# A change to a kernel

A Trainium2 kernel in raw Bass. Each change is traced through the code before it is run; then its result is given, and at the end why.

## The inputs

The reference program's inputs, by name, type and shape:

~~~text
x: float32 [1, 64, 512]
ctx_4096: float32 [1, 6272, 512]
mask_BxSxS2_ff0: float32 [1, 64, 6272]
L0_xattn_wq: float32 [512, 4096]
L0_xattn_wk: float32 [512, 1024]
L0_xattn_wv: float32 [512, 1024]
L0_xattn_wo: float32 [4096, 512]
L0_attn_w1: float32 [512, 512]
L0_attn_w2: float32 [512, 512]
L0_attn_b2: float32 [512]
L0_attn_sparse_mask: float32 [512, 512]
L0_ffn_W_res: float32 [16, 512]
L0_ffn_W_pre: float32 [4, 512]
L0_ffn_W_post: float32 [4, 512]
L0_ffn_H_res_base: float32 [4, 4]
L0_ffn_H_pre_base: float32 [4]
L0_ffn_H_post_base: float32 [4]
L0_ffn_gate: float32 [1]
L0_ffn_W_branch: float32 [128, 128]
~~~

## The kernel

This version passes the check below. Parts that the changes do not touch are left out, as marked.

~~~python
from contextlib import ExitStack
import concourse.bass as bass
from concourse import mybir
F32 = mybir.dt.float32
F32R = mybir.dt.float32r
F16 = mybir.dt.float16
ALU = mybir.AluOpType
ACT = mybir.ActivationFunctionType
AX_X = mybir.AxisListType.X
P = 128
D = 512
DC = D // P
TOK = 64
KEYS = 6272
HQ, HKV, DH = 32, 8, 128
HALF = DH // 2
KT = 7
BK = KT * P
NB = KEYS // BK
HB = BK // 2
UNITS = HKV // 2
QC = HQ // HKV * TOK
VPIECES = 4
SCALE = float(DH) ** -0.5
EPS = 1e-5
RMS_EPS = 1.1920929e-07
NS = 4
SINK = 50
INV_TAU = 10.0
SPREAD_MAX = 57.0
SUM_SCALE = 2.0 ** -41
SPREAD_FLOOR = 80.0
assert NB * BK == KEYS and UNITS == 4
def v_tiles(p):
    return range(2 * p, min(2 * p + 2, KT))
PT_TILES = (range(0, 4), range(4, KT))
LIFT = 32768.0
SC = 2 * DH
STAGED = [p for k in range(HKV) for p in (("wv" if k % 2 else "wk", k // 2), ("wq", 2 * k), ("wq", 2 * k + 1))]
def place_of(n):
    return n if n < 6 else 6 + (n - 6) % 3
def turn_of(n):
    return 1 if n < 6 else (n - 6) // 3 + 1
def halves():
    return slice(0, D // 2), slice(D // 2, D)
def need(eng, sem, value):
    if isinstance(value, int) and value <= 0:
        return
    eng.wait_ge(sem, value)
def perceiver(nc, A):
    with ExitStack() as ctx:
        def sb(name, shape, dt=F32):
            return ctx.enter_context(nc.sbuf_tensor(name, shape, dt))
        def ps(name, shape):
            return ctx.enter_context(nc.psum_tensor(name, shape, F32))
        def sem(name):
            return ctx.enter_context(nc.semaphore(name))
        base = -(-nc.sbuf_base // 32) * 32
        at = [base]
        def region(nbytes):
            here = at[0]
            at[0] += nbytes
            return here
        def place(name, shape, dt, where):
            return nc.alloc_sbuf_tensor_at(name, shape, dt, offset=where)
        R_WK_HI, R_WK_LO, R_WV_HI, R_WV_LO = (region(4 * DC * HKV * DH) for _ in range(4))
        R_CT_HI, R_CT_LO = (region(4 * DC * BK) for _ in range(2))
        R_V = region(4 * 2 * KT * 2 * DH)
        R_S = region(4 * 2 * BK)
        R_PLANES = region(2 * 2 * 2 * BK)
        R_TURNED = region(2 * 2 * KT * QC)
        R_PT = region(4 * 2 * KT * QC)
        R_KT = region(4 * 2 * 2 * BK)
        R_QT = region(4 * 2 * HQ * TOK)
        R_ROPE = region(4 * (3 * BK + 4 * HB))
        R_ACC = region(4 * HKV * QC)
        R_RAW = region(4 * KT * DC * P)
        arena = sb("arena", [P, (at[0] - base) // 4 + 16])
        assert arena is not None
        wk_hi = place("wk_hi", [P, DC, HKV * DH], F32R, R_WK_HI)
        wk_lo = place("wk_lo", [P, DC, HKV * DH], F32R, R_WK_LO)
        wv_hi = place("wv_hi", [P, DC, HKV * DH], F32R, R_WV_HI)
        wv_lo = place("wv_lo", [P, DC, HKV * DH], F32R, R_WV_LO)
        ct_hi = place("ct_hi", [P, DC, BK], F32R, R_CT_HI)
        ct_lo = place("ct_lo", [P, DC, BK], F32R, R_CT_LO)
        v_hi = place("v_hi", [P, KT, 2 * DH], F32R, R_V)
        v_lo = place("v_lo", [P, KT, 2 * DH], F32R, R_V + 4 * KT * 2 * DH)
        scores = place("scores", [P, 2, BK], F32, R_S)
        planes = place("planes", [P, 2, 2, BK], F16, R_PLANES)
        turned = place("turned", [P, 2, 2, KT, P], F16, R_TURNED)
        pt_hi = place("pt_hi", [P, KT, QC], F32R, R_PT)
        pt_lo = place("pt_lo", [P, KT, QC], F32R, R_PT + 4 * KT * QC)
        acc = place("acc", [P, HKV, QC], F32, R_ACC)
        ctx_raw = place("ctx_raw", [P, KT, DC, P], F32, R_RAW)
        STAGE_AT = [R_V, R_V + 4096, R_V + 8192, R_PT, R_PT + 4096, R_PT + 8192, R_RAW, R_RAW + 4096, R_RAW + 8192]
        stage = [place(f"stage{i}", [P, DC, SC], F32, a) for i, a in enumerate(STAGE_AT)]
        wk_f = [place("wk_f_hi", [P, DC, HKV * DH], F32, R_WK_HI), place("wk_f_lo", [P, DC, HKV * DH], F32, R_WK_LO)]
        w1_sb, w2t_sb = (w[:, :, 0:D] for w in wk_f)
        smask_sb, mixw = (w[:, :, D:2 * D] for w in wk_f)
        def both(name, shape, where):
            return place(name, shape, F32, where), place(name + "_lo", shape, F32R, where)
        WO_FIRST = [0, 4, 7, 11, 18, 25, 29, 32]
        WO_PARTS = len(WO_FIRST) - 1
        wo_early = both("wo_early", [P, 7, D], R_RAW)
        wo_wv = both("wo_wv", [P, DC, 2, D], R_WV_HI)
        wo_ct = both("wo_ct", [P, 7, D], R_CT_HI)
        wo_kt = both("wo_kt", [P, 7, D], R_KT)
        wo_rope = both("wo_rope", [P, 4, D], R_ROPE)
        wo_wk = both("wo_wk", [P, DC, 2, D], R_WK_HI)
        wo_raw, wo_lo = ([early[:, 0:4, :], early[:, 4:7, :], wv[:, :, 1, :], ct[:, :, :], kt[:, :, :], rope[:, :, :],
                          wk[:, 0:3, 1, :]]
                         for early, wv, ct, kt, rope, wk in zip(wo_early, wo_wv, wo_ct, wo_kt, wo_rope, wo_wk))
        wo_hi_wv = [place("wo_hi_wv0", [P, DC, 2, D], F32R, R_WV_HI), place("wo_hi_wv1", [P, DC, 2, D], F32R, R_WV_LO)]
        wo_hi_wk = [place("wo_hi_wk0", [P, DC, 2, D], F32R, R_WK_HI), place("wo_hi_wk1", [P, DC, 2, D], F32R, R_WK_LO)]
        wo_hi = [wo_hi_wv[0][:, :, 0, :], wo_hi_wv[1][:, 0:3, 0, :], wo_hi_wv[1][:, :, 1, :],
                 place("wo_hi_ct", [P, 7, D], F32R, R_CT_LO)[:, :, :], place("wo_hi_qt", [P, 7, D], F32R, R_QT)[:, :, :],
                 wo_hi_wk[0][:, :, 0, :], wo_hi_wk[1][:, 0:3, 0, :]]
        ACC2_AT = [R_ACC - 8192 + 2048 * k for k in range(4)] + [R_WV_LO + 3 * 4096, R_QT + 7 * 2048, R_ACC, R_ACC + 2048]
        acc2 = [place(f"acc2_{k}", [P, 4, 2, TOK], F32R, at) for k, at in enumerate(ACC2_AT)]
        assert R_CT_LO == R_CT_HI + 4 * 7 * D and R_ACC - 4 * HKV * QC >= R_ROPE + 4 * 4 * D
        kt_hi = place("kt_hi", [P, 2, BK], F32R, R_KT)
        kt_lo = place("kt_lo", [P, 2, BK], F32R, R_KT + 4 * 2 * BK)
        qt_hi = place("qt_hi", [P, HQ * TOK], F32R, R_QT)
        qt_lo = place("qt_lo", [P, HQ * TOK], F32R, R_QT + 4 * HQ * TOK)
        mask_sb, cos_sb, sin_sb = (place(name, [P, BK], F32, R_ROPE + 4 * k * BK)
                                   for k, name in enumerate(("mask_sb", "cos_sb", "sin_sb")))
        rc = place("rc", [P, 2, HB], F32, R_ROPE + 4 * 3 * BK)
        rs = place("rs", [P, 2, HB], F32, R_ROPE + 4 * (3 * BK + 2 * HB))
        rq = sb("rq", [P, QC])
        rqs = sb("rqs", [P, QC])
        ident = sb("ident", [P, P])
        x_sb = sb("x_sb", [P, D])
        xnT = sb("xnT", [P, DC, TOK])
        qtab = sb("qtab", [P, 2, TOK])
        bnst = sb("bnst", [TOK, 2, 6])
        mv = sb("mv", [TOK, 4])
        n_run = sb("n_run", [P, 2, 16])
# ... lines 138 to 181 left out
        p_kv = [ps(f"p_kv{i}", [P, 512]) for i in range(4)]
        p_o = ps("p_o", [P, 512])
        p_f = ps("p_f", [P, 512])
        x_loaded = sem("x_loaded")
        ident_loaded = sem("ident_loaded")
        qtab_loaded = sem("qtab_loaded")
        tail_loaded = sem("tail_loaded")
        stage_loaded = [sem(f"stage_loaded{i}") for i in range(len(STAGE_AT))]
        ctx_loaded = [sem(f"ctx_loaded{t}") for t in range(KT)]
        rope_loaded = sem("rope_loaded")
        mask_loaded = sem("mask_loaded")
        w12_loaded = sem("w12_loaded")
        smask_loaded = sem("smask_loaded")
        wo_loaded = [sem(f"wo_loaded{i}") for i in range(WO_PARTS)]
        wo_hi_ready = [sem(f"wo_hi_ready{i}") for i in range(WO_PARTS)]
        wo_lo_ready = [sem(f"wo_lo_ready{i}") for i in range(WO_PARTS)]
        acc_hi_ready = sem("acc_hi_ready")
        acc_lo_ready = sem("acc_lo_ready")
        w_hi_ready = sem("w_hi_ready")
        w_lo_ready = sem("w_lo_ready")
        ctx_hi_ready = sem("ctx_hi_ready")
        ctx_lo_ready = sem("ctx_lo_ready")
        q_projected = sem("q_projected")
        q_products = sem("q_products")
        q_rotated = sem("q_rotated")
        q_hi_ready = sem("q_hi_ready")
        q_lo_ready = sem("q_lo_ready")
        k_projected = sem("k_projected")
        v_projected = sem("v_projected")
        k_products = sem("k_products")
        k_rotated = sem("k_rotated")
        k_hi_ready = sem("k_hi_ready")
        k_lo_ready = sem("k_lo_ready")
        v_hi_ready = sem("v_hi_ready")
        v_lo_ready = sem("v_lo_ready")
        scores_ready = sem("scores_ready")
        scores_masked = sem("scores_masked")
        factor_ready = sem("factor_ready")
        probs_ready = sem("probs_ready")
        sums_kept = sem("sums_kept")
        plane_hi_ready = sem("plane_hi_ready")
        planes_ready = sem("planes_ready")
        hi_turned = [sem(f"hi_turned{i}") for i in range(2)]
        lo_turned = [sem(f"lo_turned{i}") for i in range(2)]
        b2_loaded = sem("b2_loaded")
        pt_hi_ready = sem("pt_hi_ready")
        pt_lo_ready = sem("pt_lo_ready")
        pv_done = sem("pv_done")
        factor_spread = sem("factor_spread")
        acc_scaled = sem("acc_scaled")
        acc_added = sem("acc_added")
        acc_cleared = sem("acc_cleared")
        dve_step = sem("dve_step")
        act_step = sem("act_step")
        pool_step = sem("pool_step")
        pe_step = sem("pe_step")
        out_stored = sem("out_stored")
        sk_shifted = sem("sk_shifted")
        sk_exp = sem("sk_exp")
        sk_summed = sem("sk_summed")
        sk_ln = sem("sk_ln")
        sk_state = sem("sk_state")
        sk_linear = sem("sk_linear")
        sk_cleared = sem("sk_cleared")
        kz_ready = sem("kz_ready")
        inv_spread = sem("inv_spread")
        acc_normal = sem("acc_normal")
        PE_XNT = 1
        PE_Y, PE_X1T, PE_Z, PE_XNT3, PE_LOGITS, PE_WIDE, PE_XPT, PE_BR, PE_BASE, PE_OUT = 6, 7, 8, 10, 11, 12, 13, 14, 15, 16
        DVE_VAR, DVE_XN, DVE_XNT = 6, 7, 8
        DVE_MIX = DVE_XNT
        DVE_LINV = DVE_MIX + 2 + 1
        DVE_MIXED = DVE_LINV + 2
        DVE_VAR2, DVE_XN2, DVE_XNT2 = DVE_MIXED + 6, DVE_MIXED + 7, DVE_MIXED + 8
        DVE_Z = DVE_XNT2 + 1
        DVE_VAR3, DVE_XF = DVE_Z + 1 + 6, DVE_Z + 1 + 7
        DVE_SQ, DVE_XNT3, DVE_MS = DVE_XF + 1, DVE_XF + 2, DVE_XF + 3
        DVE_GATE = DVE_MS + 3
        DVE_LG = DVE_GATE + 1
        DVE_SHIFT = DVE_LG + 3
        DVE_SPREAD = DVE_SHIFT + 1
        DVE_HP = DVE_SPREAD + 3
        DVE_FLAG = DVE_HP + 2
        DVE_HG = DVE_FLAG + 1
        DVE_END = DVE_HG + 3 * NS
        ACT_GELU, ACT_GATE, ACT_K, ACT_HP, ACT_GX, ACT_PRE, ACT_XPT, ACT_POST, ACT_YBR, ACT_RES, ACT_END = 1, 3, 4, 5, 6, 7, 8, 9, 10, 11, 12
        POOL_RSTD1, POOL_RSTD2, POOL_RSTD3, POOL_RRMS = 2, 3, 4, 5
        block = ctx.enter_context(nc.Block())
        @block.sync
        def _(sp):
            def load_stage(n):
                kind, i = STAGED[n]
                k, r = divmod(n, 3)
                if 6 <= n < 9:
                    sp.wait_ge(ctx_hi_ready, KT)
                    sp.wait_ge(ctx_lo_ready, KT)
                elif n >= 9 and r == 0:
                    sp.wait_ge(w_hi_ready, k)
# ... lines 280 to 285 left out
            def load_rope(b):
                need(sp, k_products, 16 * b)
                sp.dma_start(cos_sb[:, :], A["cosT"][:, bass.ds(b * BK, BK)]).then_inc(rope_loaded, 16)
                sp.dma_start(sin_sb[:, :], A["sinT"][:, bass.ds(b * BK, BK)]).then_inc(rope_loaded, 16)
            def load_ctx(b, t):
                need(sp, ctx_hi_ready, KT * (b - 1) + t + 1)
                need(sp, ctx_lo_ready, KT * (b - 1) + t + 1)
                sp.dma_start(ctx_raw[:, t, :, :],
                             A["ctxT"][:, bass.ds(b * BK + t * P, P)].rearrange("(c p) n -> p c n", p=P)
                             ).then_inc(ctx_loaded[t], 16)
            def turn_probs(h, i):
                for plane, written, read, done in ((0, plane_hi_ready, pt_hi_ready, hi_turned),
                                                   (1, planes_ready, pt_lo_ready, lo_turned)):
                    sp.wait_ge(written, 2 * h + i + 1)
                    need(sp, read, 2 * (h - 1) + i + 1)
                    sp.dma_start_transpose(turned[:, i, plane, :, :], planes[:, i, plane, :]).then_inc(done[i], 16)
            def load_mask(b):
                need(sp, scores_masked, 16 * b)
                for h in range(2):
                    sp.dma_start(mask_sb[h * TOK:(h + 1) * TOK, :], A["mask"][:, bass.ds(b * BK, BK)]
                                 ).then_inc(mask_loaded, 16)
# ... lines 307 to 313 left out
            load_rope(0)
            for t in range(4, KT):
                load_ctx(0, t)
            sp.dma_start(qtab[:, :, :], A["qrope"]).then_inc(qtab_loaded, 16)
# ... lines 318 to 327 left out
            for h in range(HKV):
# ... lines 329 to 337 left out
                if h == HKV - 3:
                    sp.wait_ge(w_hi_ready, HKV)
                    sp.wait_ge(w_lo_ready, HKV)
                    sp.wait_ge(q_projected, 2 * HKV)
                    for t in range(KT):
                        load_ctx(1, t)
            def sp_block(b):
                for h in range(HKV):
                    if h == HKV - 2:
                        load_rope(b + 1)
                    if h == HKV - 1:
                        load_mask(b + 1)
                    for i in range(2):
                        turn_probs(HKV * b + h, i)
                    for t in range(2 * h, min(2 * h + 2, KT)):
                        load_ctx(b + 1, t)
            for b in range(1, NB - 1):
                sp_block(b)
            def load_wo(i):
                a, z = WO_FIRST[i], WO_FIRST[i + 1]
                sp.dma_start(wo_raw[i], A["wo"][a * P:z * P, :].rearrange("(h p) n -> p h n", p=P)
                             ).then_inc(wo_loaded[i], 16)
            sp.wait_ge(ctx_hi_ready, KT * NB)
            sp.wait_ge(ctx_lo_ready, KT * NB)
            for h in range(HKV):
                if h == HKV - 1:
# ... lines 364 to 392 left out
            sp.wait_ge(out_stored, 16)
        def split_matmul(out, w_hi, w_lo, x_hi, x_lo, start, stop):
            nc.tensor.matmul(out, w_hi, x_hi, start=start, stop=False)
            nc.tensor.matmul(out, w_hi, x_lo, start=False, stop=False)
            return nc.tensor.matmul(out, w_lo, x_hi, start=False, stop=stop)
        def pe_project_k(pe, b, g, i):
            u = UNITS * b + g
            head, half = 2 * g + i // 2, i % 2
            need(pe, v_lo_ready, 4 * (u - 1) + i + 1)
            if i < 2 and g == 0:
                tiles = KT * b + (i + 1) * KT // 2 + 1 - i
                pe.wait_ge(ctx_hi_ready, tiles)
                pe.wait_ge(ctx_lo_ready, tiles)
# ... lines 406 to 408 left out
            for c in range(DC):
                w = slice(head * DH, (head + 1) * DH)
                last = split_matmul(p_kv[i][:, 0:HB], wk_hi[:, c, w], wk_lo[:, c, w],
                                    ct_hi[:, c, cols], ct_lo[:, c, cols], c == 0, c == DC - 1)
            last.then_inc(k_projected, 1)
        def pe_project_v(pe, b, g, i):
            u = UNITS * b + g
            pe.wait_ge(k_products, 4 * u + i + 1)
            if i == 0 and isinstance(b, int) and b == 0:
                pe.wait_ge(w_lo_ready, 2 * g + 2)
            for j, t in enumerate(v_tiles(i)):
                for c in range(DC):
                    k = slice(t * P, (t + 1) * P)
                    w = slice(g * 2 * DH, (g + 1) * 2 * DH)
                    last = split_matmul(p_kv[i][:, j * 2 * DH:(j + 1) * 2 * DH], ct_hi[:, c, k], ct_lo[:, c, k],
                                        wv_hi[:, c, w], wv_lo[:, c, w], c == 0, c == DC - 1)
            last.then_inc(v_projected, 1)
        def pe_project_q(pe, k):
            need(pe, q_products, k)
            for r in range(2):
                n = 3 * k + 1 + r
                pe.wait_ge(stage_loaded[place_of(n)], 16 * turn_of(n))
                for j in range(2):
                    for c in range(DC):
                        last = nc.tensor.matmul(p_f[:, QC + (2 * r + j) * TOK:QC + (2 * r + j + 1) * TOK],
                                                stage[place_of(n)][:, c, j * DH:(j + 1) * DH], xnT[:, c, :],
                                                start=(c == 0), stop=(c == DC - 1))
                last.then_inc(q_projected, 1)
        def pe_scores(pe, b, g, s, i):
            u = UNITS * b + g
            h = 2 * u + s
            if i == 0:
                pe.wait_ge(k_lo_ready, 4 * u + 2 * s + 2)
                if isinstance(b, int) and b == 0:
                    pe.wait_ge(q_lo_ready, 2 * g + s + 1)
            need(pe, scores_masked, 2 * h + i)
            q = slice((2 * g + s) * QC + i * P, (2 * g + s) * QC + (i + 1) * P)
            for f in range(2):
                k = slice(f * HB, (f + 1) * HB)
                last = split_matmul(p_s[:, f, 0:HB], qt_hi[:, q], qt_lo[:, q], kt_hi[:, s, k], kt_lo[:, s, k], True, True)
            last.then_inc(scores_ready, 1)
        def pe_spread(pe, h, s, g, src):
            for i in range(2):
                col = 2 * (2 * g + s) + i
                last = nc.tensor.transpose(p_f[:, i * P:(i + 1) * P], src[:, col:col + 1].to_broadcast([P, P]), ident[:, :])
            last.then_inc(factor_spread, 1)
        def pe_pv(pe, h, s, p, v_count):
            if p == 0:
                pe.wait_ge(pt_hi_ready, 2 * h + 2)
                pe.wait_ge(pt_lo_ready, 2 * h + 2)
                need(pe, acc_added, h)
            pe.wait_ge(v_lo_ready, v_count + 2 * p + 2)
            for t in PT_TILES[p]:
                w = slice(s * DH, (s + 1) * DH)
                last = split_matmul(p_o[:, 0:QC], v_hi[:, t, w], v_lo[:, t, w], pt_hi[:, t, :], pt_lo[:, t, :],
                                    t == 0, t == KT - 1)
            last.then_inc(pv_done, 1)
        def pe_slot(pe, b, g, s, prev=True, last=False):
            u = UNITS * b + g
            h = 2 * u + s
            pg, psn = (g, 0) if s else ((g - 1) % UNITS, 1)
            v_count = 4 * u if s else 4 * (u - 1)
            def fill(i):
                if s == 0:
                    pe_project_v(pe, b, g, i)
                elif g < UNITS - 1:
                    pe_project_k(pe, b, g + 1, i)
                elif not last:
                    pe_project_k(pe, b + 1, 0, i)
                else:
                    pe_mix(pe, i)
            if prev:
                pe.wait_ge(factor_ready, 2 * h)
                need(pe, acc_scaled, h - 1)
                if b == 0:
                    pe.wait_ge(q_products, min(h + 2, HKV))
                pe_spread(pe, h - 1, psn, pg, fac)
            pe_scores(pe, b, g, s, 0)
            fill(0)
            if b == 0 and h + 2 < HKV:
                need(pe, acc_scaled, h)
                pe_project_q(pe, h + 2)
            pe_scores(pe, b, g, s, 1)
            if s == 1:
                fill(1)
            if prev:
                pe_pv(pe, h - 1, psn, 0, v_count)
            fill(1 + s)
            if prev:
                pe_pv(pe, h - 1, psn, 1, v_count)
            for i in range(2 + s, VPIECES):
                if last and (g, s, i) == (UNITS - 1, 1, VPIECES - 1):
                    for k in range(2):
                        pe_inverse(pe, k)
                fill(i)
        def pe_inverse(pe, k):
            if k < 2:
                pe.wait_ge(dve_step, DVE_LINV)
                pe.wait_ge(scores_masked, 16 * NB)
            else:
                pe.wait_ge(acc_normal, k - 1)
            for i in range(4):
                col = 4 * k + i
                last = nc.tensor.transpose(p_s[:, k % 2, i * P:(i + 1) * P],
                                           l_inv[:, col:col + 1].to_broadcast([P, P]), ident[:, :])
            last.then_inc(inv_spread, 1)
        def pe_mix(pe, i):
            if i == 0:
                pe.wait_ge(w12_loaded, 32)
            pe.wait_ge(v_lo_ready, 16 * NB - 3 + i)
            for c in range(DC):
                last = nc.tensor.matmul(p_kv[i][:, :], w1_sb[:, c, i * P:(i + 1) * P], w2t_sb[:, c, :],
                                        start=(c == 0), stop=(c == DC - 1))
            last.then_inc(pe_step, 1)
        @block.tensor
        def _(pe):
            def keep_awake(n):
                for _ in range(n):
                    nc.tensor.transpose(p_s[:, 0, 0:P], ident[:, :], ident[:, :])
            pe.wait_ge(ident_loaded, 16)
            pe.wait_ge(dve_step, DVE_XN)
            for c in range(DC):
                last = nc.tensor.transpose(p_o[:, c * TOK:(c + 1) * TOK], xn[:, c * P:(c + 1) * P], ident[0:TOK, 0:TOK])
            last.then_inc(pe_step, 1)
            for i in range(3):
# ... lines 534 to 537 left out
            pe_project_q(pe, 1)
            def pe_block(b, first=False, last=False):
                for g in range(UNITS):
                    for s in range(2):
                        pe_slot(pe, b, g, s, prev=not (first and g == 0 and s == 0), last=last)
# ... lines 543 to 546 left out
            def project_out(first, end):
                for hq in range(first, end):
# ... lines 549 to 555 left out
                    sums = acc2[hq // 4][:, hq % 4, :, :].rearrange("p s t -> p (s t)")
                    nc.tensor.matmul(p_kv[0][:, :], sums, wo_hi[i][:, hq - WO_FIRST[i], :], start=(hq == 0), stop=False)
                    last = nc.tensor.matmul(p_kv[0][:, :], sums, wo_lo[i][:, hq - WO_FIRST[i], :], start=False,
                                            stop=(hq == HQ - 1))
                return last
# ... lines 561 to 572 left out
            def transpose_rows(src):
                for c in range(DC):
                    last = nc.tensor.transpose(p_f[:, c * TOK:(c + 1) * TOK], src[:, c * P:(c + 1) * P], ident[0:TOK, 0:TOK])
                last.then_inc(pe_step, 1)
            pe.wait_ge(dve_step, DVE_XN2)
            transpose_rows(xn)
            keep_awake(4)
            pe.wait_ge(dve_step, DVE_XNT2)
            for bank, half in zip((p_o, p_kv[2]), halves()):
                for c in range(DC):
                    last = nc.tensor.matmul(bank[0:TOK, 0:D // 2], xnT[:, c, :], mixw[:, c, half], start=(c == 0),
                                            stop=(c == DC - 1))
                last.then_inc(pe_step, 1)
# ... lines 586 to 589 left out
            for c in range(DC):
                last = nc.tensor.matmul(p_o[0:TOK, 0:24], xnT[:, c, :], wf_sb[:, c, :], start=(c == 0), stop=(c == DC - 1))
            last.then_inc(pe_step, 1)
            pe.wait_ge(dve_step, DVE_SPREAD)
            nc.tensor.transpose(p_kv[3][0:1, 0:TOK], zlim[:, 0:1], ident[0:TOK, 0:TOK]).then_inc(pe_step, 1)
            def stream(n):
                return slice(n * P, (n + 1) * P)
            pe.wait_ge(act_step, ACT_PRE)
            for n in range(NS):
                last = nc.tensor.matmul(p_f[:, 0:TOK], xf[:, stream(n)], w_pre[:, n, :], start=(n == 0), stop=(n == NS - 1))
            last.then_inc(pe_step, 1)
            places = ((p_kv[0][0:TOK, 0:3 * P], 0, 3), (p_kv[1][0:TOK, 0:P], 3, NS))
            eye = ident[0:TOK, 0:TOK]
            for out, a, z in places:
                nc.tensor.matmul(out, eye, x2[:, a * P:z * P], start=True, stop=False)
                nc.tensor.matmul(out, eye, t0[:, a * P:z * P], start=False, stop=False)
            pe.wait_ge(act_step, ACT_XPT)
            nc.tensor.matmul(p_kv[2][0:TOK, 0:P], xpT[:, :], wb_sb[:, :], start=True, stop=True).then_inc(pe_step, 1)
            pe.wait_ge(act_step, ACT_YBR)
            for out, a, z in places:
                for n in range(a, z):
                    last = nc.tensor.matmul(out[:, (n - a) * P:(n - a + 1) * P], w_post[:, n, :], ybr[:, :], start=False,
                                            stop=(n == 2))
            last.then_inc(pe_step, 1)
            pe.wait_ge(act_step, ACT_RES)
            for j in range(NS):
                last = nc.tensor.matmul(p_kv[1][0:TOK, 0:P], w_res[:, j, :], xf[:, stream(j)], start=False, stop=(j == NS - 1))
            last.then_inc(pe_step, 1)
        def act_v_hi(act, b, g, i):
            u = UNITS * b + g
            act.wait_ge(v_projected, 4 * u + i + 1)
            need(act, pv_done, 2 * (2 * u - 1) + i // 2 + 1)
            n = len(v_tiles(i)) * 2 * DH
            nc.scalar.activation(v_hi[:, 2 * i:2 * i + len(v_tiles(i)), :].rearrange("p t n -> p (t n)"),
                                 p_kv[i][:, 0:n], ACT.Copy).then_inc(v_hi_ready, 1)
        def act_k_hi(act, b, g, i):
            u = UNITS * b + g
            act.wait_ge(k_rotated, 4 * u + i + 1)
            f = i % 2
            nc.scalar.activation(kt_hi[:, i // 2, f * HB:(f + 1) * HB], rc[:, i % 2, 0:HB], ACT.Copy).then_inc(k_hi_ready, 1)
        def act_pt(act, h, i):
            need(act, pv_done, 2 * h)
            if isinstance(h, int) and h == 0:
                act.wait_ge(q_projected, 4)
            q = slice(i * P, (i + 1) * P)
            for plane, dst, ready, landed in ((0, pt_hi, pt_hi_ready, hi_turned), (1, pt_lo, pt_lo_ready, lo_turned)):
                act.wait_ge(landed[i], 16 * (h + 1))
                nc.scalar.activation(dst[:, :, q], turned[:, i, plane, :, :], ACT.Copy, scale=1.0 / LIFT).then_inc(ready, 1)
        def act_exp(act, b, g, s, i):
            n = 2 * (2 * (UNITS * b + g) + s) + i
            col = 2 * (2 * g + s) + i
            c = slice(col, col + 1)
            act.wait_ge(scores_masked, n + 1)
            nc.scalar.activation(fac[:, c], n_run[:, (b + 1) % 2, c], ACT.Exp, bias=n_run[:, b % 2, c], scale=-1.0
                                 ).then_inc(factor_ready, 1)
            nc.scalar.activation(scores[:, i, :], scores[:, i, :], ACT.Exp, bias=n_run[:, b % 2, c], scale=-1.0,
                                 accum_out=rsum[:, c]).then_inc(probs_ready, 1)
        def act_plane(act, b, g, s, i):
            h = 2 * (UNITS * b + g) + s
            act.wait_ge(probs_ready, 2 * h + i + 1)
            need(act, hi_turned[i], 16 * h)
            nc.scalar.activation(planes[:, i, 0, :], scores[:, i, :], ACT.Copy, scale=LIFT).then_inc(plane_hi_ready, 1)
        def act_wo_hi(act, i):
            act.wait_ge(wo_loaded[i], 16)
            if i < 2:
                act.wait_ge(v_projected, 16 * NB - 8)
            elif i < 4:
                act.wait_ge(v_projected, 16 * NB)
            elif i == 4:
                act.wait_ge(scores_ready, 16 * NB)
            else:
                act.wait_ge(pe_step, PE_XNT + VPIECES)
            nc.scalar.activation(wo_hi[i], wo_raw[i], ACT.Copy).then_inc(wo_hi_ready[i], 1)
        def act_acc_hi(act, k):
            act.wait_ge(acc_normal, k + 1)
            if k == 3:
                act.wait_ge(acc_lo_ready, 2)
            for n in range(2 * k, 2 * k + 2):
                nc.scalar.activation(acc2[n][:, :, 0, :], acc[:, n, :].rearrange("p (r t) -> p r t", t=TOK), ACT.Copy
                                     ).then_inc(acc_hi_ready, 1)
        @block.scalar
        def _(act):
            def w_hi(k):
                n = 3 * k
                act.wait_ge(stage_loaded[place_of(n)], 16 * turn_of(n))
                dst = (wv_hi if k % 2 else wk_hi)[:, :, k // 2 * SC:(k // 2 + 1) * SC]
                nc.scalar.activation(dst, stage[place_of(n)][:, :, :], ACT.Copy).then_inc(w_hi_ready, 1)
            def ctx_hi(b, t):
                act.wait_ge(ctx_loaded[t], 16 * (b + 1))
                need(act, v_projected, 16 * (b - 1) + 13 + t // 2)
                nc.scalar.activation(ct_hi[:, :, t * P:(t + 1) * P], ctx_raw[:, t, :, :], ACT.Copy).then_inc(ctx_hi_ready, 1)
            def q_hi(k):
                act.wait_ge(q_rotated, k + 1)
                nc.scalar.activation(qt_hi[:, k * QC:(k + 1) * QC], rq[:, :], ACT.Copy).then_inc(q_hi_ready, 1)
            w_hi(0)
            for t in range(KT):
# ... lines 686 to 691 left out
            q_hi(1)
            def act_slot(b, g, s, prev=True, last=False):
                h = 2 * (UNITS * b + g) + s
                def keys(i):
                    if g < UNITS - 1:
                        act_k_hi(act, b, g + 1, i)
                    elif not last:
                        act_k_hi(act, b + 1, 0, i)
                def split_ctx(at, *tiles):
                    if (g, s) == (UNITS - 1, at) and not last:
                        for t in tiles:
                            ctx_hi(b + 1, t)
# ... lines 704 to 728 left out
                else:
# ... lines 730 to 740 left out
                    if last and g == 1:
                        act_wo_hi(act, 0)
            def act_block(b, first=False, last=False):
                for g in range(UNITS):
                    for s in range(2):
                        act_slot(b, g, s, prev=not (first and g == 0 and s == 0), last=last)
# ... lines 747 to 768 left out
            def diagonals(dst, weights):
                for n in range(NS):
                    last = nc.scalar.activation(dst[:, n, :], ident[0:TOK, 0:TOK], ACT.Copy, scale=weights[:, n:n + 1])
                last.then_inc(act_step, 1)
# ... lines 773 to 797 left out
        def _(pool):
            def w_lo(k):
                n = 3 * k
                cols = slice(k // 2 * SC, (k // 2 + 1) * SC)
                hi, lo = (wv_hi, wv_lo) if k % 2 else (wk_hi, wk_lo)
                pool.wait_ge(stage_loaded[place_of(n)], 16 * turn_of(n))
                pool.wait_ge(w_hi_ready, k + 1)
                nc.gpsimd.tensor_tensor(lo[:, :, cols], stage[place_of(n)][:, :, :], hi[:, :, cols].bitcast(F32),
                                        ALU.subtract).then_inc(w_lo_ready, 1)
            def rotate_q(k):
                pool.wait_ge(q_products, k + 1)
                nc.gpsimd.tensor_tensor(rq[:, :], rq[:, :], rqs[:, :], ALU.add).then_inc(q_rotated, 1)
                pool.wait_ge(q_rotated, k + 1)
                pool.wait_ge(q_hi_ready, k + 1)
                cols = slice(k * QC, (k + 1) * QC)
                nc.gpsimd.tensor_tensor(qt_lo[:, cols], rq[:, :], qt_hi[:, cols].bitcast(F32), ALU.subtract
                                        ).then_inc(q_lo_ready, 1)
            def rotate(b, g, i):
                u = UNITS * b + g
                pool.wait_ge(k_products, 4 * u + i + 1)
                nc.gpsimd.tensor_tensor(rc[:, i % 2, 0:HB], rc[:, i % 2, 0:HB], rs[:, i % 2, 0:HB], ALU.add
                                        ).then_inc(k_rotated, 1)
                pool.wait_ge(k_rotated, 4 * u + i + 1)
                pool.wait_ge(k_hi_ready, 4 * u + i + 1)
                f = slice((i % 2) * HB, (i % 2 + 1) * HB)
                nc.gpsimd.tensor_tensor(kt_lo[:, i // 2, f], rc[:, i % 2, 0:HB], kt_hi[:, i // 2, f].bitcast(F32),
                                        ALU.subtract).then_inc(k_lo_ready, 1)
# ... lines 825 to 836 left out
            def wo_low(i):
                pool.wait_ge(wo_hi_ready[i], 1)
                nc.gpsimd.tensor_tensor(wo_lo[i], wo_raw[i], wo_hi[i].bitcast(F32), ALU.subtract).then_inc(wo_lo_ready[i], 1)
# ... lines 840 to 865 left out
        def _(dve):
            count = [0]
            def step(ins, expect=None, wait=True):
                count[0] += 1
                ins.then_inc(dve_step, 1)
                if wait:
                    dve.wait_ge(dve_step, count[0])
                assert expect is None or expect == count[0], (expect, count[0])
            def half_stats(src, k, half):
                step(nc.vector.bn_stats(bnst[:, k, :], src[:, half]))
            def layer_stats(var_at):
                step(nc.vector.bn_aggr(mv[:, 0:2], bnst[:, :, :]))
                step(nc.vector.tensor_scalar(mv[:, 1:2], mv[:, 1:2], EPS, None, ALU.add), var_at)
            def normalise(dst, src, pool_at, at):
                dve.wait_ge(pool_step, pool_at)
                step(nc.vector.tensor_scalar(dst[:, :], src[:, :], mv[:, 0:1], mv[:, 2:3], ALU.subtract, ALU.mult), at)
            def ctx_lo(b, t):
                dve.wait_ge(ctx_hi_ready, KT * b + t + 1)
                dve.wait_ge(ctx_loaded[t], 16 * (b + 1))
                k = slice(t * P, (t + 1) * P)
                nc.vector.tensor_tensor(ct_lo[:, :, k], ctx_raw[:, t, :, :], ct_hi[:, :, k].bitcast(F32), ALU.subtract
                                        ).then_inc(ctx_lo_ready, 1)
            def q_rope(k):
# ... lines 889 to 892 left out
                def heads(x):
                    return x.rearrange("p (h t) -> p h t", t=TOK)
                for dst, frm, tab in ((rq, slice(0, P), 0), (rqs, slice(0, HALF), 1), (rqs, slice(HALF, P), 1)):
                    src = frm if tab == 0 else slice(HALF - frm.start, P + HALF - frm.stop)
                    last = nc.vector.tensor_tensor(heads(dst[frm, :]), heads(p_f[src, QC:2 * QC]),
                                                   qtab[src, tab:tab + 1, :].to_broadcast([frm.stop - frm.start, 4, TOK]),
                                                   ALU.mult)
                last.then_inc(q_products, 1)
            def k_rope(b, g, i):
                u = UNITS * b + g
                dve.wait_ge(k_projected, 4 * u + i + 1)
                need(dve, k_lo_ready, 4 * u + i - 1)
                if i == 0 and g == 0:
                    dve.wait_ge(rope_loaded, 32 * (b + 1))
                f = slice((i % 2) * HB, (i % 2 + 1) * HB)
                src = p_kv[i]
                nc.vector.tensor_tensor(rc[:, i % 2, 0:HB], src[:, 0:HB], cos_sb[:, f], ALU.mult)
                nc.vector.tensor_tensor(rs[0:HALF, i % 2, 0:HB], src[HALF:P, 0:HB], sin_sb[HALF:P, f], ALU.mult)
                nc.vector.tensor_tensor(rs[HALF:P, i % 2, 0:HB], src[0:HALF, 0:HB], sin_sb[0:HALF, f], ALU.mult)\
                    .then_inc(k_products, 1)
            def v_low(b, g, i):
                u = UNITS * b + g
                dve.wait_ge(v_hi_ready, 4 * u + i + 1)
                n = len(v_tiles(i))
                tiles = slice(2 * i, 2 * i + n)
                nc.vector.tensor_tensor(v_lo[:, tiles, :].rearrange("p t n -> p (t n)"), p_kv[i][:, 0:n * 2 * DH],
                                        v_hi[:, tiles, :].bitcast(F32).rearrange("p t n -> p (t n)"), ALU.subtract
                                        ).then_inc(v_lo_ready, 1)
            def plane_low(b, g, s, i):
                h = 2 * (UNITS * b + g) + s
                dve.wait_ge(plane_hi_ready, 2 * h + i + 1)
                need(dve, lo_turned[i], 16 * h)
                nc.vector.scalar_tensor_tensor(out=planes[:, i, 1, :], in0=scores[:, i, :], scalar=LIFT,
                                               in1=planes[:, i, 0, :], op0=ALU.mult, op1=ALU.subtract
                                               ).then_inc(planes_ready, 1)
            def mask_scores(b, g, s, i):
                h = 2 * (UNITS * b + g) + s
                n = 2 * h + i
                col = 2 * (2 * g + s) + i
                c = slice(col, col + 1)
                dve.wait_ge(scores_ready, n + 1)
                if i == 0:
                    if g == 0 and s == 0:
                        dve.wait_ge(mask_loaded, 32 * (b + 1))
                    need(dve, scores_masked, 2 * h)
                need(dve, planes_ready, 2 * (h - 1) + i + 1)
                nc.vector.tensor_tensor_reduce(out=scores[:, i, :].rearrange("p (f n) -> p f n", f=2),
                                               in0=p_s[:, :, 0:HB], in1=mask_sb[:, :].rearrange("p (f n) -> p f n", f=2),
                                               scale=-1.0, scalar=n_run[:, (b + 1) % 2, c], op0=ALU.add, op1=ALU.min,
                                               accum_out=n_run[:, b % 2, c]).then_inc(scores_masked, 1)
            def keep_sums(h, g, s):
                dve.wait_ge(probs_ready, 2 * h + 2)
                dve.wait_ge(factor_ready, 2 * h + 2)
                need(dve, sums_kept, 2 * h)
                for i in range(2):
                    c = slice(2 * (2 * g + s) + i, 2 * (2 * g + s) + i + 1)
                    nc.vector.scalar_tensor_tensor(out=l_run[:, c], in0=l_run[:, c], scalar=fac[:, c], in1=rsum[:, c],
                                                   op0=ALU.mult, op1=ALU.add).then_inc(sums_kept, 1)
            def acc_scale(h, head):
                dve.wait_ge(factor_spread, h + 1)
                need(dve, acc_added, h)
                nc.vector.tensor_tensor(acc[:, head, :], acc[:, head, :], p_f[:, 0:QC], ALU.mult).then_inc(acc_scaled, 1)
            def acc_add(h, head):
                dve.wait_ge(pv_done, 2 * h + 2)
                dve.wait_ge(acc_scaled, h + 1)
                nc.vector.tensor_tensor(acc[:, head, :], acc[:, head, :], p_o[:, 0:QC], ALU.add).then_inc(acc_added, 1)
            for x in (*kz, sq):
                nc.vector.memset(x[:, :, :].rearrange("p i j -> p (i j)"), 0.0).then_inc(sk_cleared, 1)
            dve.wait_ge(sk_cleared, 3)
            nc.vector.memset(sq[:, :, 7], SUM_SCALE).then_inc(sk_cleared, 1)
            step(nc.vector.memset(n_run[:, 1, :], 3.0e38), wait=False)
            step(nc.vector.memset(l_run[:, :], 0.0), wait=False)
            nc.vector.memset(acc[:, :, :].rearrange("p h n -> p (h n)"), 0.0).then_inc(acc_cleared, 1)
            dve.wait_ge(x_loaded, 16)
            for k, half in enumerate(halves()):
                half_stats(x_sb[0:TOK, :], k, half)
            layer_stats(DVE_VAR)
            normalise(xn, x_sb[0:TOK, :], POOL_RSTD1, DVE_XN)
            for t in range(4):
                ctx_lo(0, t)
            dve.wait_ge(pe_step, PE_XNT)
            step(nc.vector.tensor_copy(xnT[:, :, :].rearrange("p c n -> p (c n)"), p_o[:, 0:DC * TOK]), DVE_XNT)
            for t in range(4, KT):
                ctx_lo(0, t)
            k_rope(0, 0, 0)
            k_rope(0, 0, 1)
            k_rope(0, 0, 2)
            q_rope(0)
            k_rope(0, 0, 3)
            q_rope(1)
            dve.wait_ge(acc_cleared, 1)
            def wo_low(i):
                dve.wait_ge(wo_hi_ready[i], 1)
                nc.vector.tensor_tensor(wo_lo[i], wo_raw[i], wo_hi[i].bitcast(F32), ALU.subtract).then_inc(wo_lo_ready[i], 1)
            def acc_normalise(k):
                dve.wait_ge(inv_spread, k + 1)
                dve.wait_ge(acc_added, min(8 * (NB - 1) + 2 * k + 2, 8 * NB))
                nc.vector.tensor_tensor(acc[:, 2 * k:2 * k + 2, :], acc[:, 2 * k:2 * k + 2, :],
                                        p_s[:, k % 2, :].rearrange("p (h n) -> p h n", h=2), ALU.mult).then_inc(acc_normal, 1)
            def acc_low(k):
                for n in range(2 * k, 2 * k + 2):
                    dve.wait_ge(acc_hi_ready, n + 1)
                    nc.vector.tensor_tensor(acc2[n][:, :, 1, :], acc[:, n, :].rearrange("p (r t) -> p r t", t=TOK),
                                            acc2[n][:, :, 0, :].bitcast(F32), ALU.subtract).then_inc(acc_lo_ready, 1)
            def dve_slot(b, g, s, prev=True, last=False):
                h = 2 * (UNITS * b + g) + s
                ph = (2 * g + s - 1) % HKV
                def fill(i):
                    if s == 0:
                        v_low(b, g, i)
                    elif g < UNITS - 1:
                        k_rope(b, g + 1, i)
                    elif not last:
                        k_rope(b + 1, 0, i)
                    else:
                        dve.wait_ge(pe_step, PE_XNT + i + 1)
                        if i == 0:
                            dve.wait_ge(smask_loaded, 16)
                        step(nc.vector.tensor_tensor(mixw[:, i, :], p_kv[i][:, :], smask_sb[:, i, :], ALU.mult))
                def split_ctx(at, *tiles):
                    if (g, s) == (UNITS - 1, at) and not last:
                        for t in tiles:
                            ctx_lo(b + 1, t)
# ... lines 1016 to 1047 left out
                else:
                    fill(2)
                    acc_add(h - 1, ph)
                    if last and g == UNITS - 1:
# ... lines 1052 to 1055 left out
                        fill(3)
            def dve_block(b, first=False, last=False):
                for g in range(UNITS):
                    for s in range(2):
                        dve_slot(b, g, s, prev=not (first and g == 0 and s == 0), last=last)
# ... lines 1061 to 1076 left out
            dve.wait_ge(x_loaded, 32)
            step(nc.vector.tensor_tensor(t0[:, :], p_kv[0][TOK:P, :], x_sb[TOK:P, :], ALU.add))
            step(nc.vector.tensor_tensor(x1[:, :], p_kv[0][0:TOK, :], t0[:, :], ALU.add))
            for k, half in enumerate(halves()):
                half_stats(x1, k, half)
# ... lines 1082 to 1086 left out
            for k, half in enumerate(halves()):
                dve.wait_ge(pe_step, PE_Z + k)
                step(nc.vector.tensor_tensor(t0[:, half], (p_o, p_kv[2])[k][0:TOK, 0:D // 2], b2_sb[:, half], ALU.add),
                     DVE_Z + k, wait=False)
            for k, half in enumerate(halves()):
                dve.wait_ge(act_step, ACT_GELU + k)
                step(nc.vector.tensor_tensor(x2[:, half], x2[:, half], x1[:, half], ALU.add))
                half_stats(x2, k, half)
            layer_stats(DVE_VAR3)
            normalise(xf, x2, POOL_RSTD3, DVE_XF)
            step(nc.vector.tensor_tensor_reduce(out=t0[:, :], in0=xf[:, :], in1=xf[:, :], scale=1.0, scalar=0.0,
                                                op0=ALU.mult, op1=ALU.add, accum_out=mv[:, 0:1]), DVE_SQ, wait=False)
            dve.wait_ge(pe_step, PE_XNT3)
            step(nc.vector.tensor_copy(xnT[:, :, :].rearrange("p c n -> p (c n)"), p_f[:, 0:DC * TOK]), DVE_XNT3,
                 wait=False)
            dve.wait_ge(dve_step, DVE_SQ)
            step(nc.vector.tensor_scalar(mv[:, 1:2], mv[:, 0:1], 1.0 / D, RMS_EPS, ALU.mult, ALU.add), DVE_MS)
            dve.wait_ge(act_step, ACT_GATE)
            step(nc.vector.tensor_scalar(gg[:, 1:2], gg[:, 0:1], 1.0, None, ALU.add))
            step(nc.vector.reciprocal(gg[:, 2:3], gg[:, 1:2]))
            step(nc.vector.tensor_tensor(gg[:, 3:4], gg[:, 0:1], gg[:, 2:3], ALU.mult), DVE_GATE)
            dve.wait_ge(pe_step, PE_LOGITS)
            dve.wait_ge(pool_step, POOL_RRMS)
            step(nc.vector.scalar_tensor_tensor(out=lg[:, :], in0=p_o[0:TOK, 0:24], scalar=mv[:, 2:3], in1=hb_sb[:, :],
                                                op0=ALU.mult, op1=ALU.add), DVE_LG)
            def fours(x):
                return x.rearrange("p (k n) -> p k n", n=4)
# ... lines 1114 to 1116 left out
            step(nc.vector.tensor_scalar(sh[:, 0:16], sh[:, 0:16], -SPREAD_FLOOR / INV_TAU, None, ALU.max), DVE_SHIFT,
                 wait=False)
            dve.wait_ge(dve_step, DVE_SHIFT)
            step(nc.vector.tensor_reduce(zlim[:, 0:1], sh[:, 0:16], AX_X, ALU.min), DVE_SPREAD, wait=False)
            def rows_of(x, order):
                return x[:, :].rearrange(f"p (i j) -> p {order}", j=NS)
            def inner(x):
                return x[:, :].unsqueeze(1).to_broadcast([TOK, NS, NS])
            def outer(x):
                return x[:, :].unsqueeze(2).to_broadcast([TOK, NS, NS])
            HALVES = (("i j", vv, uu), ("j i", uu, vv))
            def flat(x):
                return x[:, :, :].rearrange("p i j -> p (i j)")
            def sink_scan(r):
                nc.vector.tensor_tensor_scan(flat(sx), flat(sq), flat(kz[r]), 0.0, ALU.mult, ALU.add).then_inc(sk_linear, 1)
            def sink_quotients():
                def to_rows(n):
                    return sx[:, n:n + NS - 1, 7].unsqueeze(1).to_broadcast([TOK, NS, NS - 1])
                nc.vector.tensor_copy(sq[:, :, 2:7:2], to_rows(1)).then_inc(sk_linear, 1)
                nc.vector.reciprocal(sq[:, :, 1:7:2], to_rows(0)).then_inc(sk_linear, 1)
            def sink_weigh(r):
                nc.vector.tensor_tensor(rows_of(tt, "i j"), rows_of(kk, HALVES[r][0]), inner(HALVES[r][1]), ALU.mult
                                        ).then_inc(sk_linear, 1)
            def sink_sum(src):
                nc.vector.tensor_reduce(sums[:, :], rows_of(src, "i j"), AX_X, ALU.add).then_inc(sk_linear, 1)
            dve.wait_ge(act_step, ACT_K)
            nc.vector.tensor_reduce(sx[:, :, 7], rows_of(kk, "i j"), AX_X, ALU.add).then_inc(sk_linear, 1)
            dve.wait_ge(act_step, ACT_HP)
            step(nc.vector.tensor_reduce(hsum[:, 0:2], fours(hp[:, :]), AX_X, ALU.add), wait=False)
            dve.wait_ge(sk_linear, 1)
            sink_quotients()
            dve.wait_ge(dve_step, DVE_HP - 2)
            step(nc.vector.reciprocal(hsum[:, 2:4], hsum[:, 0:2]), wait=False)
            dve.wait_ge(kz_ready, 1)
            dve.wait_ge(sk_linear, 3)
            sink_scan(1)
            dve.wait_ge(dve_step, DVE_HP - 1)
            step(nc.vector.tensor_tensor(fours(hp[:, :]), fours(hp[:, :]), hsum[:, 2:4].unsqueeze(2).to_broadcast([TOK, 2, 4]),
                                         ALU.mult), DVE_HP, wait=False)
            dve.wait_ge(sk_linear, 4)
            sink_quotients()
# ... lines 1158 to 1179 left out
            with dve.If(again == 1):
# ... lines 1181 to 1184 left out
                with dve.Fori(0, SINK) as it:
                    for r, (order, other, mine) in enumerate(HALVES):
                        done = 8 * it + 4 * r + 2
                        dve.wait_ge(sk_state, done)
                        nc.vector.tensor_tensor(t_in, rows_of(zz, order), inner(other), ALU.add).then_inc(sk_state, 1)
                        dve.wait_ge(sk_state, done + 1)
                        nc.vector.tensor_reduce(mx4[:, :], t_in, AX_X, ALU.max).then_inc(sk_state, 1)
                        dve.wait_ge(sk_state, done + 2)
                        nc.vector.tensor_tensor(t_in, t_in, outer(mx4), ALU.subtract).then_inc(sk_shifted, 1)
                        dve.wait_ge(sk_exp, 2 * it + r + 1)
                        nc.vector.tensor_reduce(sm4[:, :], e_in, AX_X, ALU.add).then_inc(sk_summed, 1)
                        dve.wait_ge(sk_ln, 2 * it + r + 1)
                        nc.vector.tensor_tensor(mine[:, :], lns[:, :], mx4[:, :], ALU.add).then_inc(sk_state, 1)
                        dve.wait_ge(sk_state, done + 3)
                        nc.vector.tensor_scalar(mine[:, :], mine[:, :], -1.0, None, ALU.mult).then_inc(sk_state, 1)
                dve.wait_ge(sk_state, 8 * SINK + 2)
                nc.vector.tensor_tensor(t_in, rows_of(zz, "i j"), inner(vv), ALU.add).then_inc(sk_state, 1)
                dve.wait_ge(sk_state, 8 * SINK + 3)
                nc.vector.tensor_tensor(t_in, t_in, outer(uu), ALU.add).then_inc(sk_shifted, 1)
                dve.wait_ge(sk_exp, 2 * SINK + 1)
            step(nc.vector.tensor_scalar(hg[:, :], hres[:, :], gg[:, 2:3], None, ALU.mult), DVE_HG)
            dve.wait_ge(pe_step, PE_BASE)
            for j in range(NS):
                for i in range(NS - 1):
# ... lines 1209 to 1211 left out
                    step(nc.vector.scalar_tensor_tensor(out=o, in0=xf[:, j * P:(j + 1) * P],
                                                        scalar=hg[:, NS * i + j:NS * i + j + 1],
                                                        in1=o if j else p_kv[0][0:TOK, i * P:(i + 1) * P], op0=ALU.mult, op1=ALU.add), wait=False)
            assert count[0] == DVE_END, (count[0], DVE_END)
def rope_tables():
    import numpy as np
    inv = (np.float32(1.0) / np.power(np.float32(10000.0), np.arange(0, DH, 2, dtype=np.float32) / np.float32(DH))).astype(np.float32)
    ang = (np.arange(KEYS, dtype=np.float32)[:, None] * inv[None, :]).astype(np.float64)
    return np.cos(ang).astype(np.float32), np.sin(ang).astype(np.float32)
def kernel(x, ctx_4096, mask_BxSxS2_ff0, L0_xattn_wq, L0_xattn_wk, L0_xattn_wv, L0_xattn_wo, L0_attn_w1, L0_attn_w2,
# ... lines 1222 to 1245 left out
    A = {k: nc.dram_tensor(f"in_{k}", v.shape, mybir.dt.from_np(v.dtype), kind="ExternalInput").ap()
         for k, v in arrays.items()}
    A["out"] = nc.dram_tensor("out_x", (TOK, D), F32, kind="ExternalOutput").ap()
# ... lines 1249 to 1252 left out
~~~

## The check

Each version is built for the chip and then run in the instruction-level simulator with its race detector on. The run must end, and the outputs must be finite and agree with the reference within bounds. A version can fail by a data race, a semaphore race, a deadlock, NaN or inf, wrong values, a read of memory that it has not written, or a refusal by the build. The simulator fills memory that was never written with NaN and refuses most reads of bytes that still belong to an earlier tile.

## Change 1, to the kernel above

~~~diff
--- before.py
+++ after.py
@@ -83,6 +83,7 @@
         wv_lo = place("wv_lo", [P, DC, HKV * DH], F32R, R_WV_LO)
         ct_hi = place("ct_hi", [P, DC, BK], F32R, R_CT_HI)
         ct_lo = place("ct_lo", [P, DC, BK], F32R, R_CT_LO)
+        pt_both = place("pt_both", [P, 2, KT, QC], F32R, R_PT)
         v_hi = place("v_hi", [P, KT, 2 * DH], F32R, R_V)
         v_lo = place("v_lo", [P, KT, 2 * DH], F32R, R_V + 4 * KT * 2 * DH)
         scores = place("scores", [P, 2, BK], F32, R_S)
@@ -229,6 +230,7 @@
         pv_done = sem("pv_done")
         factor_spread = sem("factor_spread")
         acc_scaled = sem("acc_scaled")
+        low_added = sem("low_added")
         acc_added = sem("acc_added")
         acc_cleared = sem("acc_cleared")
         dve_step = sem("dve_step")
@@ -460,8 +462,8 @@
             pe.wait_ge(v_lo_ready, v_count + 2 * p + 2)
             for t in PT_TILES[p]:
                 w = slice(s * DH, (s + 1) * DH)
-                last = split_matmul(p_o[:, 0:QC], v_hi[:, t, w], v_lo[:, t, w], pt_hi[:, t, :], pt_lo[:, t, :],
-                                    t == 0, t == KT - 1)
+                nc.tensor.matmul(p_o[:, :], v_hi[:, t, w], pt_both[:, :, t, :], start=(t == 0), stop=False)
+                last = nc.tensor.matmul(p_o[:, 0:QC], v_lo[:, t, w], pt_hi[:, t, :], start=False, stop=(t == KT - 1))
             last.then_inc(pv_done, 1)
         def pe_slot(pe, b, g, s, prev=True, last=False):
             u = UNITS * b + g
@@ -955,6 +957,8 @@
             def acc_add(h, head):
                 dve.wait_ge(pv_done, 2 * h + 2)
                 dve.wait_ge(acc_scaled, h + 1)
+                nc.vector.tensor_tensor(acc[:, head, :], acc[:, head, :], p_o[:, QC:2 * QC], ALU.add).then_inc(low_added, 1)
+                dve.wait_ge(low_added, h + 1)
                 nc.vector.tensor_tensor(acc[:, head, :], acc[:, head, :], p_o[:, 0:QC], ALU.add).then_inc(acc_added, 1)
             for x in (*kz, sq):
                 nc.vector.memset(x[:, :, :].rearrange("p i j -> p (i j)"), 0.0).then_inc(sk_cleared, 1)
~~~

### Trace

1. The diff, hunk by hunk.
 - Hunk 1: new F32R view `pt_both` [P, 2, KT, QC] at `R_PT`.
 - Hunk 2: new semaphore `low_added`.
 - Hunk 3: in `pe_pv`, three matmuls per tile become two. The first covers all 512 columns of `p_o`, the second columns 0:256.
 - Hunk 4: `acc_add` gains an add of `p_o[:, QC:2 * QC]`, an increment of `low_added` and a wait on it.

2. Geometry of `pt_both`. QC = 32 // 8 * 64 = 256 and KT = 7. Plane 0 starts at `R_PT`, plane 1 at 4*7*256 = 7168 bytes further. `pt_lo` sits at `R_PT + 4 * KT * QC`, the same 7168. The view is 14336 bytes and the region is `4 * 2 * KT * QC` = 14336. For t = 0, 3 and 6 the slices start at elements 0, 768, 1536 in each plane, exactly `pt_hi[:, t, :]` and `pt_lo[:, t, :]`. No new space is taken.

3. Who writes those bytes? `act_pt` writes `dst[:, :, q]` as `pt_hi` and `pt_lo`, both F32R, for i = 0, 1. Nothing writes under the name `pt_both`. Is the read ordered? `pe_pv` at p == 0 waits `pt_hi_ready` and `pt_lo_ready` at 2h+2, so all four activations are complete. The next overwrite waits `need(act, pv_done, 2 * h)`, and `pv_done` rides on the last matmul of each part. By address the ordering holds on both sides. Whether the builder traces F32R producers by tensor name is not printed; each printed split operand is read by TensorE under the name it was written with. This stays a residual doubt.

4. Operand legality of the wide matmul. The moving operand is [P, 2, 256], with element steps 1792 and 1 and partitions in dim 0 only. It streams 512 columns, the limit the Trainium skill gives for one moving operand, into 512 fp32 = 2048 bytes, one bank. The output `p_o[:, :]` is 2-D while the operand is 3-D, with equal counts. No printed line pins whether the builder wants equal ranks; `project_out` flattens its stationary operand, which leaves a second small doubt.

5. Accumulation bits. At t = 0 the wide matmul has `start=True`: bits of the bank are cleared, 512 columns are overwritten and set. The narrow one then adds v_lo·pt_hi into 0:256. At t = 3 both add; the wait between parts 0 and 1 issues no other `p_o` write in `pe_slot`, since fills use `p_kv`, scores `p_s`, and spreads `p_f`. At t = 6 only columns 0:256 see `stop=True`. Does an upper half without a stop matter? The skill's PSUM page says `last_mm` acts like no flag on hardware. For the simulator, the tail supplies a case: `p_kv[0]` gets `stop=(n == 2)` on columns 256:384 alone, yet columns 0:256 are read afterwards.

6. Values. Low half: sum of v_hi·pt_lo. High half: sum of v_hi·pt_hi + v_lo·pt_hi. Together these are the three products of the old `split_matmul`, differing only in fp32 rounding order.

7. `acc_add` on VectorE. For h = 0: waits `pv_done` 2 and `acc_scaled` 1, adds the low half, `low_added` becomes 1, waits for 1, adds the high half, `acc_added` becomes 1. A middle h = 27 waits for 28; the last, h = 55 (56 heads over seven blocks), for 56. One increment per call, each by VectorE, so the value is unambiguous. The same-engine read after write on `acc` is covered by that wait. Each add has one PSUM input; shapes are [P, 256] throughout.

8. Reuse of `p_o`. Does the next wide start overwrite an unread upper half? `need(pe, acc_added, h)` precedes part 0, and `acc_added` follows the low add's completion. Later `acc_scale` also needs `acc_added`. In the startup, `p_o[:, 0:256]` is copied to `xnT` long before; early Q projection and tail lines are left out. The final head's reads precede `acc_normalise(3)` through `acc_added`.

9. Deadlock? The new wait follows its own increment on one in-order queue; no cross-engine edge is added. `act_slot` and `dve_slot` are partly left out, but call `acc_add` as before.

10. Weighing. Ordering, addresses and arithmetic close on printed lines. The riskiest access is the 512-column read through `pt_both`, closed by the two `2 * h + 2` waits. The remaining risk is a build refusal over the aliased F32R name or the 3-D/2-D pairing, which no printed line establishes. A pass is expected.

Verdict before the run: it passes the check (chance of passing: 73 in 100).

### Result

The version read memory that it had not written, or went out of bounds.

~~~text
RuntimeError: Attempt to read data for sbuf tensor pt_both_55 (id: 13) accessed memory that's potentially conflicting with
  - pt_hi_61 (line 65, 
~~~

## Trying a fix

The refused read is of `pt_both_55`, and the message names `pt_hi_61` as a tensor that potentially conflicts; it is cut after "line 65, ". The only printed reader of `pt_both` is the wide matmul in `pe_pv`, but no line writes that tensor. `act_pt` fills the same 2 * 7168 bytes as `pt_hi` and `pt_lo`, so the simulator sees bytes of other tensors. Hunk 1 set this off with a third allocation at `R_PT`. Step 3 raised the name question but closed it by address. The `2 * h + 2` waits order the data and need no change. The repair has to make writer and reader use one tensor, so `pt_hi` and `pt_lo` become its two planes, which covers both planes and every printed use.

~~~diff
--- before.py
+++ after.py
@@ -90,6 +90,6 @@
         planes = place("planes", [P, 2, 2, BK], F16, R_PLANES)
         turned = place("turned", [P, 2, 2, KT, P], F16, R_TURNED)
-        pt_hi = place("pt_hi", [P, KT, QC], F32R, R_PT)
-        pt_lo = place("pt_lo", [P, KT, QC], F32R, R_PT + 4 * KT * QC)
+        pt_hi = pt_both[:, 0, :, :]
+        pt_lo = pt_both[:, 1, :, :]
         acc = place("acc", [P, HKV, QC], F32, R_ACC)
         ctx_raw = place("ctx_raw", [P, KT, DC, P], F32, R_RAW)
~~~

Both activations now write `pt_both`, the tensor that the wide matmul reads, at unchanged addresses. The slices `dst[:, :, q]` and `pt_hi[:, t, :]` index a view, as `mixw[:, i, :]` already does. No space or count changes. The stage tensors still share `R_PT`, but their bytes were overwritten by another tensor before as well. The remaining risk is a fault hidden so far in the 512-column accumulation or in reading its upper half without a stop; a pass is likely. Chance of passing: 88 in 100.

The patched version passed the check.

The run confirms the one-tensor repair and the 512-column accumulation under the check; it was not run on a chip. The patch keeps the whole change and gives up nothing, yet addresses, waits and data stay the same, so only the ownership check is satisfied. Step 3 did not close the name question; it left "a residual doubt".

## Why change 1 failed

The deciding rule is the check's statement that the simulator "refuses most reads of bytes that still belong to an earlier tile", applied per named tensor. Before the change, `split_matmul` read the probabilities through `pt_hi` and `pt_lo`, the names under which `act_pt` wrote them, so reader and writer shared an owner.

On a chip, likely no harm: the planes start 0 and 7168 bytes into `R_PT`, as before, and `pt_hi_ready` and `pt_lo_ready` at `2 * h + 2` order the read. By the Trainium skill's SBUF page an operand is encoded as a start address with steps and counts, so a name has no place in it. Not run on a chip.

The trace in hindsight. Step 3 stopped short. It recorded "Nothing writes under the name `pt_both`", then took "By address the ordering holds on both sides" as enough and kept the name only as a doubt about F32R producers in the builder. The check already stated that most reads of bytes that still belong to an earlier tile are refused. The kernel showed the pattern: every printed split operand is read under the name that wrote it, and the first three `wo_hi` parts are each written and read through one slice of `wo_hi_wv[0]` or `wo_hi_wv[1]`, not read through a second tensor over the bytes just written.

Step 10 then called the access "closed by the two `2 * h + 2` waits", which order events but do not change ownership. It also named a build refusal as the remaining risk, while the fault was a refused read.

The counts in step 7 are right: the wait is for h + 1, which is 28 at h = 27 and 56 at h = 55; they say nothing about ownership. The byte and element counts in steps 2 and 4 recount correctly. Step 9 is wrong that `act_slot` calls `acc_add`, which is defined in the VectorE program and called in `dve_slot`; its finding on deadlock does not change. The rank doubt in step 4 is settled for the builder by the patched version, which keeps that pairing and passes. The same run accepts the upper half of `p_o` without a stop, as step 5 expected.

To carry over. When a change adds a second placed tensor over bytes that other tensors write, check that each read uses the tensor, or a view of the tensor, that last wrote the bytes; waits and matching addresses do not satisfy a checker that tracks ownership by tensor.
